# Prologue rework: one semaphore per weight-load DMA, and a new order for the weight loads, layer norms, projections and first-window attention ahead of the main loop

A Trainium2 kernel in raw Bass for eight cores, reviewed for correctness before it was run.

## The reference

~~~python
import numpy as np
import jax
import jax.numpy as jnp
def _softmax(x, axis=-1):
    return jax.nn.softmax(x, axis=axis)
def _gelu(x):
    return jax.nn.gelu(x, approximate=True)
def _silu(x):
    return jax.nn.silu(x)
def _sigmoid(x):
    return jax.nn.sigmoid(x)
def _layernorm(x, axis=-1, eps=1e-5):
    m = jnp.mean(x, axis=axis, keepdims=True)
    v = jnp.var(x, axis=axis, keepdims=True)
    return (x - m) / jnp.sqrt(v + eps)
def _scatter_add(tgt, idx, src, axis=0):
    return tgt.at[idx].add(src)
def _segment_sum(src, seg, n):
    return jax.ops.segment_sum(src, seg, n)
kernel_name = 'mk_prb_d1_jaxref_1024_a4d800'
def setup_inputs(seed: int = 0):
    np.random.seed(seed)
    _w = jnp.asarray
    def _L0_attn_setup():
        import jax, jax.numpy as jnp
        import numpy as np
        B, S, H = (2, 8192, 1024)
        NUM_HEADS = 16
        HEAD_DIM = H // NUM_HEADS
        KERNEL = 7
        DILATION = 1
        SCALE = 1.0 / np.sqrt(HEAD_DIM)
        key = jax.random.key(seed)
        ks = jax.random.split(key, 9)
        init = 0.02
        return {'hidden_states': jax.random.normal(ks[0], (B, S, H), dtype=jnp.float32), 'w_q': jax.random.normal(ks[1], (H, H), dtype=jnp.float32) * init, 'b_q': jnp.zeros((H,), dtype=jnp.float32), 'w_k': jax.random.normal(ks[2], (H, H), dtype=jnp.float32) * init, 'b_k': jnp.zeros((H,), dtype=jnp.float32), 'w_v': jax.random.normal(ks[3], (H, H), dtype=jnp.float32) * init, 'b_v': jnp.zeros((H,), dtype=jnp.float32), 'w_o': jax.random.normal(ks[4], (H, H), dtype=jnp.float32) * init, 'b_o': jnp.zeros((H,), dtype=jnp.float32)}
    _L0_attn_in = _L0_attn_setup()
    def _L0_ffn_setup():
        import jax, jax.numpy as jnp
        import numpy as np
        EPS = 1e-05
        @jax.custom_vjp
        def ste_quantize(w):
            scale = jnp.maximum(jnp.mean(jnp.abs(w)), EPS)
            return jnp.clip(jnp.round(w / scale), -1.0, 1.0)
        def _ste_fwd(w):
            return (ste_quantize(w), None)
        def _ste_bwd(_, g):
            return (g,)
        ste_quantize.defvjp(_ste_fwd, _ste_bwd)
        key = jax.random.key(seed)
        k1, k2 = jax.random.split(key)
        x = jax.random.normal(k1, (8, 8192, 1024), dtype=jnp.float32)
        weight = jax.random.normal(k2, (1024, 1024), dtype=jnp.float32) * 0.02
        return {'x': x, 'weight': weight}
    _L0_ffn_in = _L0_ffn_setup()
    _d = {
        "L0_attn_hidden_states": _L0_attn_in["hidden_states"],
        "L0_attn_w_q": _L0_attn_in["w_q"],
        "L0_attn_b_q": _L0_attn_in["b_q"],
        "L0_attn_w_k": _L0_attn_in["w_k"],
        "L0_attn_b_k": _L0_attn_in["b_k"],
        "L0_attn_w_v": _L0_attn_in["w_v"],
        "L0_attn_b_v": _L0_attn_in["b_v"],
        "L0_attn_w_o": _L0_attn_in["w_o"],
        "L0_attn_b_o": _L0_attn_in["b_o"],
        "L0_ffn_weight": _L0_ffn_in["weight"],
    }
    _x0 = _d["L0_attn_hidden_states"]
    _d["L0_attn_hidden_states"] = jax.random.normal(jax.random.fold_in(jax.random.key(seed), 1), (2, 16384, 1024), dtype=_x0.dtype)
    del _x0
    return _d
def reference(L0_attn_hidden_states, L0_attn_w_q, L0_attn_b_q, L0_attn_w_k, L0_attn_b_k, L0_attn_w_v, L0_attn_b_v, L0_attn_w_o, L0_attn_b_o, L0_ffn_weight):
    def _L0_attn_ref(hidden_states, w_q, b_q, w_k, b_k, w_v, b_v, w_o, b_o):
        import jax, jax.numpy as jnp
        import numpy as np
        B, S, H = (2, 8192, 1024)
        NUM_HEADS = 16
        HEAD_DIM = H // NUM_HEADS
        KERNEL = 7
        DILATION = 1
        SCALE = 1.0 / np.sqrt(HEAD_DIM)
        b, s, h = hidden_states.shape
        q = hidden_states @ w_q + b_q
        k = hidden_states @ w_k + b_k
        v = hidden_states @ w_v + b_v
        q = q.reshape(b, s, NUM_HEADS, HEAD_DIM).transpose(0, 2, 1, 3)
        k = k.reshape(b, s, NUM_HEADS, HEAD_DIM).transpose(0, 2, 1, 3)
        v = v.reshape(b, s, NUM_HEADS, HEAD_DIM).transpose(0, 2, 1, 3)
        offsets = (jnp.arange(KERNEL) - KERNEL // 2) * DILATION
        idx = jnp.arange(s)[:, None] + offsets[None, :]
        valid = (idx >= 0) & (idx < s)
        idx_c = jnp.clip(idx, 0, s - 1)
        k_win = k[:, :, idx_c, :]
        v_win = v[:, :, idx_c, :]
        scores = jnp.einsum('bhsd,bhskd->bhsk', q, k_win) * SCALE
        scores = jnp.where(valid[None, None], scores, -jnp.inf)
        attn = jax.nn.softmax(scores, axis=-1)
        out = jnp.einsum('bhsk,bhskd->bhsd', attn, v_win)
        out = out.transpose(0, 2, 1, 3).reshape(b, s, h)
        return out @ w_o + b_o
    def _L0_ffn_ref(x, weight):
        import jax, jax.numpy as jnp
        import numpy as np
        EPS = 1e-05
        @jax.custom_vjp
        def ste_quantize(w):
            scale = jnp.maximum(jnp.mean(jnp.abs(w)), EPS)
            return jnp.clip(jnp.round(w / scale), -1.0, 1.0)
        def _ste_fwd(w):
            return (ste_quantize(w), None)
        def _ste_bwd(_, g):
            return (g,)
        ste_quantize.defvjp(_ste_fwd, _ste_bwd)
        w_ternary = ste_quantize(weight)
        scale = jnp.maximum(jnp.mean(jnp.abs(weight)), EPS)
        return jnp.einsum('bsi,oi->bso', x, w_ternary * scale)
    x = L0_attn_hidden_states
    xn = _layernorm(x, axis=-1)
    x = x + _L0_attn_ref(xn, L0_attn_w_q, L0_attn_b_q, L0_attn_w_k, L0_attn_b_k, L0_attn_w_v, L0_attn_b_v, L0_attn_w_o, L0_attn_b_o) + _L0_ffn_ref(xn, L0_ffn_weight)
    return x
~~~

## The kernel before

This version passed the check below.

~~~python
import contextlib
import ml_dtypes
import numpy as np
import concourse.bass as bass
import concourse.mybir as mybir
from concourse.bass_utils import run_bass_kernel_spmd
F32 = mybir.dt.float32
BF16 = mybir.dt.bfloat16
AF = mybir.ActivationFunctionType
ALU = mybir.AluOpType
AX = mybir.AxisListType
H = 1024
NH = 16
NC = 8
OWN = 4096
TQ = 122
KW = 128
NW = 34
BW = 4
NB = (NW + BW - 1) // BW
BQ = BW * TQ
BK = BQ + KW - TQ
NL = 33
NO = OWN // KW
RT = 5
RC = RT * KW
AR = 2 * KW
ROWS = NL * KW
NEG = -1.0e30
def nwin(b):
    return min(BW, NW - BW * b)
def own_rows(i):
    return min(TQ, OWN - TQ * i)
def first_tile(b):
    return BQ * b // KW
def last_tile(b):
    return (TQ * (BW * b + nwin(b)) + KW - TQ - 1) // KW
def out_block(t):
    return min(b for b in range(NB) if first_tile(b) <= t and t + 1 <= last_tile(b))
def out_step(t):
    return (KW * t + KW - 1) // TQ
class Queues:
    def __init__(self):
        self.items = {e: [] for e in ("sync", "gpsimd", "tensor", "vector", "scalar")}
        self.count = {}
        self.point = {}
        self.seen = {e: {} for e in self.items}
    def do(self, eng, f, key=None):
        sem = None
        if key is not None:
            sem = eng
            self.count[sem] = self.count.get(sem, 0) + 1
            self.point[key] = (sem, self.count[sem])
        self.items[eng].append((f, sem, 1))
    def dma(self, eng, slot, f, key):
        self.count[slot] = self.count.get(slot, 0) + 16
        self.point[key] = (slot, self.count[slot])
        self.items[eng].append((f, slot, 16))
    def need(self, eng, *keys):
        for key in keys:
            sem, value = self.point[key]
            if self.seen[eng].get(sem, 0) < value:
                self.seen[eng][sem] = value
                self.items[eng].append((None, sem, value))
def build_program():
    nc = bass.Bass("TRN2", target_bir_lowering=False)
    x_h = nc.dram_tensor("x", [ROWS, H], F32, kind="ExternalInput").ap()
    w_h = {n: nc.dram_tensor(n, [H, H], F32, kind="ExternalInput").ap()
           for n in ("wq", "wk", "wv", "wo", "wft")}
    bias_h = nc.dram_tensor("bias", [128, 24], F32, kind="ExternalInput").ap()
    bo_h = nc.dram_tensor("bo", [128, H], F32, kind="ExternalInput").ap()
    id_h = nc.dram_tensor("idm", [128, 128], BF16, kind="ExternalInput").ap()
    mk_h = nc.dram_tensor("mk", [128, 3 * KW], F32, kind="ExternalInput").ap()
    out_h = nc.dram_tensor("out", [OWN, H], F32, kind="ExternalOutput").ap()
    q = Queues()
    NX, NR, NP = 3, 4, 3
    tile_of = {out_step(t): t for t in range(NO)}
    slots = (["cm", "cb", "ci", "bo"] + [f"{n}{k}" for n in ("wq", "wk", "wv", "wo") for k in range(2)] + [f"x{k}" for k in range(5)] + [f"r{k}" for k in range(NR)]
             + [f"o{k}" for k in range(NR)] + [f"t{k}{j}" for k in range(3) for j in range(RT)] + [f"te{k}" for k in range(2)]
             + [f"f{k}" for k in range(8)])
    with contextlib.ExitStack() as st:
        def sb(name, cols, dt):
            return st.enter_context(nc.sbuf_tensor(name, [128, cols], dt))
        def ps(name, cols=1024, dt=F32):
            return st.enter_context(nc.psum_tensor(name, [128, cols], dt))
        w_b = {n: sb(n + "_b", 8 * H, BF16) for n in ("wq", "wk", "wv", "wo", "wft")}
        xnt = [sb(f"xnt{k}", 8 * RC, BF16) for k in range(3)]
        qt = [sb(f"qt{k}", 8 * BQ + 8, BF16) for k in range(2)]
        kt = [sb(f"kt{k}", 8 * BK, BF16) for k in range(2)]
        v_sb = [sb(f"v{k}", H, BF16) for k in range(2)]
        x_sb = [sb(f"x{k}", H, F32) for k in range(NX)]
        xn = [sb(f"xn{k}", H, BF16) for k in range(2)]
        sm = [sb(f"sm{k}", 8 * KW, F32) for k in range(2)]
        en = [sb(f"en{k}", 8 * KW, BF16) for k in range(2)]
        et2 = sb("et", 2 * H, BF16)
        et = [et2[:, H * k:H * k + H] for k in range(2)]
        idm = sb("idm_sb", 128, BF16)
        att = sb("att", 8 * AR, BF16)
        xr = [sb(f"xr{k}", H, F32) for k in range(NR)]
        brow = sb("brow", H, F32)
        mk = sb("mk_sb", 3 * KW, F32)
        bias = sb("bias_sb", 24, F32)
        bq8 = sb("bq8", 8, F32)
        bvb = sb("bvb", 8 * 128, BF16)
        ones = sb("ones", 128, F32)
        cst = sb("cst", 4, F32)
        bst = [sb(f"bst{k}", 12, F32) for k in range(2)]
        mv = [sb(f"mv{k}", 4, F32) for k in range(2)]
        nmx = [sb(f"nmx{k}", 8, F32) for k in range(2)]
        den = [sb(f"den{k}", 8, F32) for k in range(2)]
        rec = [sb(f"rec{k}", 8, F32) for k in range(2)]
        wab = sb("wab", 16, F32)
        p_p, p_s, p_f = ps("p_p", 512 * NP), ps("p_s"), ps("p_f")
        p_a = ps("p_a", 512)
        p_t = [p_a[:, :].bitcast(BF16), p_f[:, 0:512].bitcast(BF16)]
        wf32 = ([xr[k][:, :] for k in range(NR)]
                + [xnt[2][:, 2 * H * k:2 * H * k + 2 * H].bitcast(F32) for k in range(2)]
                + [et2[:, :].bitcast(F32), att[:, :].bitcast(F32)])
        sems = {n: st.enter_context(nc.semaphore("s_" + n))
                for n in ["sync", "gpsimd", "tensor", "vector", "scalar"] + slots}
        block = st.enter_context(nc.Block())
        def rows_of(b, c, row, n):
            lo = c * RC + row - KW * first_tile(b)
            return xnt[b % 3][:, lo:lo + n]
        def weight_load(n, half, parts=(0, 1)):
            cols = slice(512 * half, 512 * half + 512)
            for k in parts:
                q.dma("gpsimd", f"{n}{half}", lambda e, k=k: e.dma_start(
                    w_b[n][:, 4 * k * H:(4 * k + 4) * H].rearrange("p (c n) -> p c n", c=4, n=H)[:, :, cols],
                    w_h[n][512 * k:512 * k + 512, cols].rearrange("(c p) n -> p c n", c=4, p=128)),
                    ("w", n, half))
        def constant_load():
            q.dma("sync", "cb", lambda e: e.dma_start(bias[:, :], bias_h[:, :]), "bias")
            q.dma("sync", "cm", lambda e: e.dma_start(mk[:, :], mk_h[:, :]), "mk")
        def consts():
            q.do("vector", lambda e: e.memset(ones[:, :], 1.0))
            q.do("vector", lambda e: e.memset(cst[:, 0:1], 1e-5))
            for k in range(2):
                q.do("vector", lambda e, k=k: e.memset(en[k][:, :], 0.0), "en0")
            for k in range(2):
                q.do("vector", lambda e, k=k: e.memset(qt[k][:, 8 * BQ:8 * BQ + 8], 0.0), "qt0")
            q.do("vector", lambda e: e.memset(cst[:, 1:2], -0.5), "cst")
        def bias_forms():
            q.need("vector", "bias")
            q.do("vector", lambda e: e.tensor_scalar_mul(bq8[:, :], bias[:, 0:8], 0.125), "bq8")
            q.do("vector", lambda e: e.tensor_copy(
                bvb[:, :].rearrange("p (c n) -> p c n", c=8, n=128),
                bias[:, 16:24][:, :, None].broadcast_to([128, 8, 128])), "bvb")
        def x_at(r):
            return {3: sm[0], 4: sm[1]}.get(r, x_sb[r % NX])
        def x_load(r):
            if r >= 5:
                q.need("sync", ("xn", {6: 0, 7: 1}.get(r, r - NX)))
            q.dma("sync", f"x{r % 5}", lambda e: e.dma_start(
                x_at(r)[:, :], x_h[KW * r:KW * r + KW, :]), ("x", r))
        def stats(r):
            xs, bs, m = x_at(r), bst[r % 2], mv[r % 2]
            q.need("vector", ("x", r), "cst")
            for k in range(2):
                q.do("vector", lambda e, k=k: e.bn_stats(
                    bs[:, 6 * k:6 * k + 6], xs[:, 512 * k:512 * k + 512]), ("bst", r, k))
            q.need("vector", ("bst", r, 1))
            if r >= 2:
                q.need("vector", ("xn", r - 2))
            q.do("vector", lambda e: e.bn_aggr(m[:, 0:2], bs[:, 0:12]), ("mv", r))
        def rstd(r):
            m = mv[r % 2]
            q.need("scalar", ("mv", r))
            q.do("scalar", lambda e: e.activation(
                m[:, 2:3], m[:, 1:2], AF.Ln, bias=cst[:, 0:1]), ("ln", r))
            q.need("scalar", ("ln", r))
            q.do("scalar", lambda e: e.activation(
                m[:, 3:4], m[:, 2:3], AF.Exp, scale=cst[:, 1:2]), ("rstd", r))
        def normalise(r):
            xs, m, xo = x_at(r), mv[r % 2], xn[r % 2]
            q.need("vector", ("rstd", r))
            if r >= 2:
                q.need("vector", *xn_read[r - 2])
            q.do("vector", lambda e: e.tensor_scalar(
                xo[:, :], xs[:, :], m[:, 0:1], m[:, 3:4], ALU.subtract, ALU.mult), ("xn", r))
        xn_read = {r: [] for r in range(NL)}
        def region_free(eng, b):
            if b == 2:
                q.need(eng, ("ternk", 4), ("ternk", 5))
            if b >= 3:
                t = max(t for t in range(NO) if out_block(t) == b - 3)
                q.need(eng, ("f", t), ("v", BW * (b - 3) + BW - 1), ("qk", b - 3))
        def region_at(b, r):
            lo = KW * (r - first_tile(b))
            return xnt[b % 3][:, :].rearrange("p (c n) -> p c n", c=8, n=RC)[:, :, lo:lo + KW]
        def xn_by_dma(b, r):
            q.need("sync", ("xn", r))
            region_free("sync", b)
            q.dma("sync", f"t{b % 3}{r - first_tile(b)}", lambda e: e.dma_start_transpose(region_at(b, r), xn[r % 2][:, :]),
                  ("xnt", b, r))
            xn_read[r].append(("xnt", b, r))
        t_last = {}
        def xn_by_pe(r, *blocks):
            q.need("tensor", ("xn", r), "idm")
            if r >= 2:
                q.need("tensor", t_last[r - 2])
            for c in range(8):
                q.do("tensor", lambda e, c=c: e.transpose(
                    p_t[r % 2][:, KW * c:KW * c + KW], xn[r % 2][:, 128 * c:128 * c + 128], idm[:, :]),
                    ("txn", r) if c == 7 else None)
            xn_read[r].append(("txn", r))
            for b in blocks:
                q.need("scalar", ("txn", r))
                q.do("scalar", lambda e, b=b: e.copy(
                    region_at(b, r), p_t[r % 2].rearrange("p (c n) -> p c n", c=8, n=KW)), ("xnt", b, r))
                t_last[r] = ("xnt", b, r)
        jobs = [0]
        def next_bank():
            n = jobs[0]
            jobs[0] += 1
            if n >= NP:
                q.need("tensor", ("pev", n - NP))
            return n, p_p[:, 512 * (n % NP):512 * (n % NP) + 512]
        def tiles_of(b):
            return range(first_tile(b), last_tile(b) + 1)
        def q_job(b, c):
            n, bank = next_bank()
            m = TQ * nwin(b)
            q.need("tensor", ("w", "wq", c // 4), *[("xnt", b, r) for r in tiles_of(b)])
            for k in range(8):
                q.do("tensor", lambda e, k=k: e.matmul(
                    bank[:, 0:m],
                    w_b["wq"][:, k * H + 128 * c:k * H + 128 * c + 128],
                    rows_of(b, k, BQ * b + 3, m),
                    start=(k == 0), stop=(k == 7)), ("pj", n) if k == 7 else None)
            q.need("scalar", ("pj", n), "bq8")
            if b >= 2:
                q.need("scalar", ("s", BW * (b - 2) + BW - 1, 1))
            q.do("scalar", lambda e: e.activation(
                qt[b % 2][:, c * BQ:c * BQ + m], bank[:, 0:m], AF.Identity,
                bias=bq8[:, c:c + 1], scale=0.125), ("pev", n))
            q.point[("q", b, c)] = q.point[("pev", n)]
        def k_job(b, c, by="vector"):
            n, bank = next_bank()
            m = TQ * nwin(b) + KW - TQ
            q.need("tensor", ("w", "wk", c // 4), *[("xnt", b, r) for r in tiles_of(b)])
            for k in range(8):
                q.do("tensor", lambda e, k=k: e.matmul(
                    bank[:, 0:m],
                    w_b["wk"][:, k * H + 128 * c:k * H + 128 * c + 128],
                    rows_of(b, k, BQ * b, m),
                    start=(k == 0), stop=(k == 7)), ("pj", n) if k == 7 else None)
            q.point[("qk", b)] = q.point[("pj", n)]
            q.need(by, ("pj", n), "bias")
            if b >= 2:
                q.need(by, ("s", BW * (b - 2) + BW - 1, 1))
            to = kt[b % 2][:, c * BK:c * BK + m]
            if by == "vector":
                q.do("vector", lambda e: e.tensor_scalar(
                    to, bank[:, 0:m], bias[:, 8 + c:9 + c], None, ALU.add), ("pev", n))
            else:
                q.do("scalar", lambda e: e.activation(
                    to, bank[:, 0:m], AF.Identity, bias=bias[:, 8 + c:9 + c]), ("pev", n))
            q.point[("k", b, c)] = q.point[("pev", n)]
        v_open = {}
        def v_job(i, jh):
            b, w = divmod(i, BW)
            n, bank = next_bank()
            q.need("tensor", ("w", "wv", jh), *[("xnt", b, r) for r in tiles_of(b)])
            for k in range(8):
                q.do("tensor", lambda e, k=k: e.matmul(
                    bank, rows_of(b, k, TQ * i, KW),
                    w_b["wv"][:, k * H + 512 * jh:k * H + 512 * jh + 512],
                    start=(k == 0), stop=(k == 7)), ("pj", n) if k == 7 else None)
            if jh == 1:
                q.point[("v", i)] = q.point[("pj", n)]
            v_open[(i, jh)] = (n, bank)
        def v_evict(i, jh):
            n, bank = v_open.pop((i, jh))
            q.need("scalar", ("pj", n))
            if i >= 2:
                q.need("scalar", ("av", i - 2, 1))
            q.do("scalar", lambda e: e.copy(v_sb[i % 2][:, 512 * jh:512 * jh + 512], bank), ("pev", n))
            q.point[("vsb", i, jh)] = q.point[("pev", n)]
        def scores(i, hf):
            b, w = divmod(i, BW)
            q.need("tensor", "qt0")
            for c in range(4 * hf, 4 * hf + 4):
                q.need("tensor", ("q", b, min(c + 1, 7)), ("k", b, c))
            if i >= 1 or hf:
                q.need("tensor", ("sadd", i, 0) if hf else ("sadd", i - 1, 1))
            for c in range(4 * hf, 4 * hf + 4):
                for par in range(2):
                    col = 512 * par + KW * (c % 4)
                    rows = slice(64 * par, 64 * par + 64)
                    q.do("tensor", lambda e, c=c, col=col, rows=rows: e.matmul(
                        p_s[:, col:col + KW],
                        qt[b % 2][rows, c * BQ + w * TQ:c * BQ + w * TQ + KW],
                        kt[b % 2][rows, c * BK + w * TQ:c * BK + w * TQ + KW],
                        start=True, stop=True),
                        ("s", i, hf) if (c % 4 == 3 and par == 1) else None)
        def heads(t, n=TQ):
            return t[0:n, :].rearrange("p (h n) -> p h n", h=8, n=KW)
        def mask_max(i, hf):
            mt = 0 if i == 0 else (2 if i == NW - 1 else 1)
            q.need("vector", ("s", i, hf), "mk")
            if i >= 1:
                q.need("vector", ("en", i - 1, hf))
            q.do("vector", lambda e: e.tensor_tensor(
                heads(sm[hf]), heads(p_s),
                mk[0:TQ, KW * mt:KW * mt + KW][:, None, :].broadcast_to([TQ, 8, KW]),
                ALU.add), ("sadd", i, hf))
            q.need("vector", ("sadd", i, hf))
            if i >= 1:
                q.need("vector", ("exp", i - 1, hf))
            q.do("vector", lambda e: e.tensor_reduce(
                nmx[hf][0:TQ, :], heads(sm[hf]), AX.X, ALU.max, negate=True), ("nmx", i, hf))
        def exps(i, hf, of=range(8)):
            q.need("scalar", ("nmx", i, hf))
            if i >= 1:
                q.need("scalar", ("rec", i - 1, hf))
            for h in of:
                q.do("scalar", lambda e, h=h: e.activation(
                    sm[hf][0:TQ, KW * h:KW * h + KW], sm[hf][0:TQ, KW * h:KW * h + KW], AF.Exp,
                    bias=nmx[hf][0:TQ, h:h + 1], accum_out=den[hf][0:TQ, h:h + 1]),
                    ("exp", i, hf) if h == 7 else None)
        def weights(i, hf):
            q.need("vector", ("exp", i, hf))
            q.do("vector", lambda e: e.reciprocal(rec[hf][0:TQ, :], den[hf][0:TQ, :]), ("rec", i, hf))
            q.need("vector", ("rec", i, hf))
            if i >= 1:
                q.need("vector", ("et", i - 1, hf))
            else:
                q.need("vector", "en0")
            q.do("vector", lambda e: e.tensor_tensor(
                heads(en[hf]), heads(sm[hf]),
                rec[hf][0:TQ, :][:, :, None].broadcast_to([TQ, 8, KW]), ALU.mult), ("en", i, hf))
        def e_transpose(i, hf):
            q.need("sync", ("en", i, hf), ("av", i - 1, hf) if i >= 1 else ("ternk", 6))
            q.dma("sync", f"te{hf}", lambda e: e.dma_start_transpose(
                et[hf].rearrange("p (h n) -> p h n", h=8, n=KW), en[hf][:, :]), ("et", i, hf))
        def att_v(i, hf):
            q.need("tensor", ("et", i, hf), ("vsb", i, hf))
            if i >= 1 or hf:
                q.need("tensor", ("att", i, 0) if hf else ("att", i - 1, 1))
            for c in range(4):
                for par in range(2):
                    col, h = TQ * c, 4 * par + c
                    q.do("tensor", lambda e, c=4 * hf + c, par=par, col=col, h=h: e.matmul(
                        p_a[64 * par:64 * par + 64, col:col + TQ],
                        v_sb[i % 2][:, 128 * c + 64 * par:128 * c + 64 * par + 64],
                        et[hf][:, KW * h:KW * h + TQ],
                        start=True, stop=True), ("av", i, hf) if (c == 3 and par == 1) else None)
        def att_evict(i, hf):
            n = own_rows(i)
            q.need("scalar", ("av", i, hf))
            if i == 0:
                q.need("scalar", ("ternk", 7))
            if TQ * i + n > AR:
                q.need("scalar", ("o", (TQ * i + n - 1 - AR) // KW))
            done = 0
            while done < n:
                at = (TQ * i + done) % AR
                m = min(n - done, AR - at)
                q.do("scalar", lambda e, done=done, at=at, m=m: e.activation(
                    att[:, :].rearrange("p (c n) -> p c n", c=8, n=AR)[:, 4 * hf:4 * hf + 4, at:at + m],
                    p_a[:, 0:4 * TQ].rearrange("p (c n) -> p c n", c=4, n=TQ)[:, :, done:done + m],
                    AF.Copy, scale=wab[:, 13:14]), ("att", i, hf))
                done += m
        def p_out(t):
            return p_s if t == NO - 1 else p_f
        def f_proj(t):
            b = out_block(t)
            acc = p_out(t)
            q.need("tensor", "wft", *[("xnt", b, r) for r in (t, t + 1)])
            if t == NO - 1:
                q.need("tensor", ("sadd", NW - 1, 1))
            elif t >= 1:
                q.need("tensor", ("out", t - 1))
            for k in range(8):
                for jh in range(2):
                    q.do("tensor", lambda e, k=k, jh=jh: e.matmul(
                        acc[:, 512 * jh:512 * jh + 512], rows_of(b, k, KW * t + 3, KW),
                        w_b["wft"][:, k * H + 512 * jh:k * H + 512 * jh + 512],
                        start=(k == 0), stop=False), ("f", t) if (k == 7 and jh == 1) else None)
        def o_proj(t):
            i = out_step(t)
            acc = p_out(t)
            q.need("tensor", ("w", "wo", 0), ("w", "wo", 1), ("att", i, 0))
            order = [(k, jh) for k in range(8) for jh in range(2)]
            if t == NO - 1:
                order = [(k, jh) for kh in range(2) for jh in range(2) for k in range(4 * kh, 4 * kh + 4)]
            for k, jh in order:
                if (k, jh) == (4, 0):
                    q.need("tensor", ("att", i, 1))
                lo = k * AR + KW * t % AR
                q.do("tensor", lambda e, k=k, jh=jh, lo=lo: e.matmul(
                    acc[:, 512 * jh:512 * jh + 512], att[:, lo:lo + KW],
                    w_b["wo"][:, k * H + 512 * jh:k * H + 512 * jh + 512],
                    start=False, stop=(k == 7)), ("oh", t, jh) if k == 7 else None)
            q.point[("o", t)] = q.point[("oh", t, 1)]
        def xr_load(t):
            q.need("sync", ("st", t - NR) if t >= NR else ("ternk", t))
            q.dma("sync", f"r{t % NR}", lambda e: e.dma_start(
                xr[t % NR][:, :], x_h[3 + KW * t:3 + KW * t + KW, :]), ("xr", t))
        def xr_bias(t):
            q.need("gpsimd", ("xr", t), "brow")
            q.do("gpsimd", lambda e: e.tensor_tensor(
                xr[t % NR][:, :], xr[t % NR][:, :], brow[:, :], ALU.add), ("xrb", t))
        def out_add(t):
            q.need("vector", ("o", t), ("xrb", t))
            q.do("vector", lambda e: e.scalar_tensor_tensor(
                xr[t % NR][:, :], p_f[:, :], wab[:, 12:13], xr[t % NR][:, :], ALU.mult, ALU.add),
                ("out", t))
        def store(t):
            q.need("sync", ("out", t))
            q.dma("sync", f"o{t % NR}", lambda e: e.dma_start(
                out_h[KW * t:KW * t + KW, :], xr[t % NR][:, :]), ("st", t))
        def wf_load(k):
            q.dma("sync", f"f{k}", lambda e: e.dma_start(
                wf32[k], w_h["wft"][128 * k:128 * k + 128, :]), ("wf", k))
        def wf_abs(k, by):
            q.need(by, ("wf", k))
            if by == "vector":
                q.do("vector", lambda e: e.tensor_reduce(
                    wab[:, k:k + 1], wf32[k], AX.X, ALU.add, apply_absolute_value=True), ("wabs", k))
            else:
                q.do("scalar", lambda e: e.activation(
                    w_b["wft"][:, k * H:(k + 1) * H], wf32[k], AF.Abs, accum_out=wab[:, k:k + 1]),
                    ("wabs", k))
        def wf_scale():
            q.need("vector", *[("wabs", k) for k in range(8)])
            q.do("vector", lambda e: e.tensor_reduce(
                wab[:, 8:9], wab[:, 0:8], AX.X, ALU.add), "wsum")
            q.need("tensor", "wsum", t_last[7])
            q.do("tensor", lambda e: e.matmul(
                p_f[:, 0:1], ones[:, :], wab[:, 8:9], start=True, stop=True), "wtot")
            q.need("vector", "wtot")
            q.do("vector", lambda e: e.tensor_scalar(
                wab[:, 9:10], p_f[:, 0:1], 1.0 / (H * H), 1e-5, ALU.mult, ALU.max), "wscale")
            q.need("vector", "wscale")
            q.do("vector", lambda e: e.tensor_scalar_mul(wab[:, 12:13], wab[:, 9:10], -1.0), "wneg")
            q.need("vector", "wneg")
            q.do("vector", lambda e: e.reciprocal(wab[:, 13:14], wab[:, 12:13]))
            q.do("vector", lambda e: e.tensor_scalar_mul(wab[:, 10:11], wab[:, 9:10], 0.5))
            q.do("vector", lambda e: e.tensor_scalar_mul(wab[:, 11:12], wab[:, 9:10], -0.5), "wthr")
        def wf_tern(j, k):
            up = w_b["wft"][:, k * H:(k + 1) * H]
            dn = brow[:, 512 * (j % 2):512 * (j % 2) + 512].bitcast(BF16)
            q.need("vector", "wthr")
            if j >= 2:
                q.need("vector", ("tern", j - 2))
            q.do("vector", lambda e: e.tensor_scalar(
                dn, wf32[k], wab[:, 10:11], None, ALU.is_gt), ("wup", k))
            q.need("vector", ("wup", k))
            q.do("vector", lambda e: e.scalar_tensor_tensor(
                up, wf32[k], wab[:, 11:12], dn, ALU.is_lt, ALU.subtract), ("tern", j))
            q.point["wft"] = q.point[("ternk", k)] = q.point[("tern", j)]
        def bias_half(jh):
            n, bank = next_bank()
            q.need("tensor", ("w", "wo", jh), "bvb")
            for k in range(8):
                q.do("tensor", lambda e, k=k: e.matmul(
                    bank, bvb[:, 128 * k:128 * k + 128],
                    w_b["wo"][:, k * H + 512 * jh:k * H + 512 * jh + 512],
                    start=(k == 0), stop=(k == 7)), ("pj", n) if k == 7 else None)
            q.need("vector", ("pj", n), "bo")
            q.do("vector", lambda e: e.tensor_tensor(
                brow[:, 512 * jh:512 * jh + 512], bank, brow[:, 512 * jh:512 * jh + 512],
                ALU.add), ("pev", n))
            q.point["brow"] = q.point[("pev", n)]
        def bias_row():
            bias_half(0)
            bias_half(1)
        x_load(0)
        q.dma("sync", "ci", lambda e: e.dma_start(idm[:, :], id_h[:, :]), "idm")
        for r in (1, 2, 3):
            x_load(r)
        constant_load()
        q.need("gpsimd", ("x", 1))
        weight_load("wq", 0, (0,))
        q.need("gpsimd", ("x", 2))
        weight_load("wq", 0, (1,))
        q.need("sync", ("w", "wq", 0))
        x_load(4)
        consts()
        stats(0)
        rstd(0)
        for r in range(1, 4):
            stats(r)
            normalise(r - 1)
            rstd(r)
            xn_by_pe(r - 1, 0)
        bias_forms()
        normalise(3)
        for r in (5, 6, 7):
            x_load(r)
        q.need("gpsimd", ("x", 6))
        weight_load("wq", 1)
        weight_load("wk", 0)
        weight_load("wk", 1)
        xn_by_pe(3, 0, 1)
        for c in range(4):
            q_job(0, c)
            if c >= 1:
                stats(3 + c)
                rstd(3 + c)
                normalise(3 + c)
            if c >= 2:
                xn_by_pe(2 + c, 1)
        stats(7)
        rstd(7)
        normalise(7)
        xn_by_pe(6, 1)
        xn_by_pe(7, 1)
        q.need("sync", ("w", "wk", 0))
        for k in range(8):
            wf_load(k)
        q.need("gpsimd", ("wf", 5))
        weight_load("wv", 0)
        weight_load("wv", 1)
        weight_load("wo", 0)
        weight_load("wo", 1)
        for r in range(8, 8 + NX):
            x_load(r)
        for k in range(8):
            wf_abs(k, "vector")
        terns = list(enumerate((6, 7, 4, 5, 0, 1, 2, 3)))
        def some_terns(lo, hi):
            for j, k in terns[lo:hi]:
                wf_tern(j, k)
        for b, c in ([(1, c) for c in range(4)] + [(0, c) for c in range(4, 8)]
                     + [(1, c) for c in range(4, 8)]):
            q_job(b, c)
        for c in range(8):
            k_job(0, c, "scalar")
        scores(0, 0)
        mask_max(0, 0)
        k_job(1, 0, "scalar")
        k_job(1, 1, "scalar")
        wf_scale()
        some_terns(0, 2)
        scores(0, 1)
        mask_max(0, 1)
        some_terns(2, 4)
        for c in range(2, 8):
            k_job(1, c, "scalar")
            exps(0, (c - 2) // 3, ((0, 1), (2, 3, 4), (5, 6, 7))[(c - 2) % 3])
            if c == 5:
                weights(0, 0)
                some_terns(4, 6)
        v_job(0, 0)
        v_evict(0, 0)
        v_job(0, 1)
        v_evict(0, 1)
        weights(0, 1)
        e_transpose(0, 0)
        e_transpose(0, 1)
        def stats_of_step(s):
            b = 2 + s // BW
            r = first_tile(b) + 1 + s % BW if b < NB else NL
            return r if b < NB and r <= last_tile(b) else None
        def layer_norm_step(s):
            b, r = 2 + s // BW, stats_of_step(s)
            if r is not None:
                if s == 0:
                    stats(r)
                    rstd(r)
                normalise(r)
                if s % BW == 0:
                    xn_by_dma(b, r - 1)
                xn_by_dma(b, r)
                if r + NX < NL:
                    x_load(r + NX)
        def output_step(s):
            before = tile_of.get(s - 1)
            if before is not None:
                out_add(before)
                store(before)
        for s in range(NW):
            b, w = divmod(s, BW)
            n = s + 1
            t = tile_of.get(s)
            after = stats_of_step(s + 1)
            qk = b >= 1 and b + 1 < NB
            if qk or n == NW:
                output_step(s)
                layer_norm_step(s)
            if qk:
                for c in (2 * w, 2 * w + 1):
                    q_job(b + 1, c)
                    k_job(b + 1, c)
            if n < NW:
                scores(n, 0)
                mask_max(n, 0)
                v_job(n, 0)
                v_evict(n, 0)
                if qk:
                    exps(n, 0)
                v_job(n, 1)
                v_evict(n, 1)
                if not qk:
                    output_step(s)
                scores(n, 1)
                mask_max(n, 1)
                if not qk:
                    layer_norm_step(s)
            if t is not None and t + 2 < NO and t >= 1:
                xr_load(t + 2)
            if t is not None and t >= 1:
                xr_bias(t)
            if after is not None:
                stats(after)
            if qk and n < NW:
                weights(n, 0)
            att_v(s, 0)
            att_evict(s, 0)
            if not qk and n < NW:
                exps(n, 0)
                weights(n, 0)
            if n < NW:
                e_transpose(n, 0)
            if t is not None:
                f_proj(t)
            if s == 0:
                some_terns(6, 8)
            if n < NW:
                exps(n, 1, range(4))
            att_v(s, 1)
            att_evict(s, 1)
            if n < NW:
                exps(n, 1, range(4, 8))
            if after is not None:
                rstd(after)
            if n < NW:
                weights(n, 1)
                e_transpose(n, 1)
            if s == 0:
                q.need("sync", "wft")
                q.dma("sync", "bo", lambda e: e.dma_start(brow[:, :], bo_h[:, :]), "bo")
                for k in range(3):
                    xr_load(k)
            if t == 0:
                bias_row()
                xr_bias(0)
            if t is not None:
                o_proj(t)
        t = NO - 1
        for jh in range(2):
            cols = slice(512 * jh, 512 * jh + 512)
            q.need("vector", ("oh", t, jh), ("xrb", t))
            q.do("vector", lambda e, cols=cols: e.scalar_tensor_tensor(
                xr[t % NR][:, cols], p_out(t)[:, cols], wab[:, 12:13], xr[t % NR][:, cols],
                ALU.mult, ALU.add), ("outh", jh))
            q.need("sync", ("outh", jh))
            q.dma("sync", f"o{t % NR}", lambda e, cols=cols: e.dma_start(
                out_h[KW * t:KW * t + KW, cols], xr[t % NR][:, cols]), ("st", t))
        for t in range(NO - NR, NO):
            q.need("sync", ("st", t))
        def run(e, items):
            for f, sem, n in items:
                if f is None:
                    e.wait_ge(sems[sem], n)
                elif sem is None:
                    f(e)
                else:
                    f(e).then_inc(sems[sem], n)
        @block.sync
        def _(e):
            run(e, q.items["sync"])
        @block.gpsimd
        def _(e):
            run(e, q.items["gpsimd"])
        @block.tensor
        def _(e):
            run(e, q.items["tensor"])
        @block.vector
        def _(e):
            run(e, q.items["vector"])
        @block.scalar
        def _(e):
            run(e, q.items["scalar"])
    return nc
def make_masks(core):
    t = np.arange(128)[:, None]
    j = np.arange(KW)[None, :]
    band = (j >= t) & (j <= t + 6)
    m = np.stack([band, band, band])
    half = NC // 2
    if core % half == 0:
        m[0][:, :3] = False
    if core % half == half - 1:
        m[2][:, OWN + 3 - TQ * (NW - 1):] = False
    add = np.where(m, np.float32(0.0), np.float32(NEG)).astype(np.float32)
    return np.ascontiguousarray(add.transpose(1, 0, 2).reshape(128, 3 * KW))
def kernel(L0_attn_hidden_states, L0_attn_w_q, L0_attn_b_q, L0_attn_w_k, L0_attn_b_k,
           L0_attn_w_v, L0_attn_b_v, L0_attn_w_o, L0_attn_b_o, L0_ffn_weight):
    x = np.ascontiguousarray(np.asarray(L0_attn_hidden_states, dtype=np.float32).reshape(-1, H))
    n_tok = x.shape[0]
    assert n_tok == NC * OWN
    xp = np.concatenate([np.zeros((3, H), np.float32), x,
                         np.zeros((ROWS - OWN - 3, H), np.float32)], axis=0)
    def vec(b):
        return np.asarray(b, np.float32).reshape(8, 128).T
    shared = {
        "wq": np.ascontiguousarray(L0_attn_w_q, dtype=np.float32),
        "wk": np.ascontiguousarray(L0_attn_w_k, dtype=np.float32),
        "wv": np.ascontiguousarray(L0_attn_w_v, dtype=np.float32),
        "wo": np.ascontiguousarray(L0_attn_w_o, dtype=np.float32),
        "wft": np.ascontiguousarray(np.asarray(L0_ffn_weight, np.float32).T),
        "bias": np.ascontiguousarray(np.concatenate(
            [vec(L0_attn_b_q), vec(L0_attn_b_k), vec(L0_attn_b_v)], axis=1)),
        "bo": np.ascontiguousarray(np.broadcast_to(
            np.asarray(L0_attn_b_o, np.float32).reshape(1, H), (128, H))),
    }
    nc = build_program()
    in_maps = []
    for c in range(NC):
        in_maps.append({**shared, "idm": np.eye(128).astype(ml_dtypes.bfloat16), "x": np.ascontiguousarray(xp[c * OWN:c * OWN + ROWS]),
                        "mk": make_masks(c)})
    res = run_bass_kernel_spmd(nc, in_maps, core_ids=list(range(NC)))
    out = np.concatenate([r["out"] for r in res.results], axis=0)
    return out.reshape(2, n_tok // 2, H).astype(np.float32)
~~~

## The change

Each weight half is loaded by two DMAs, and each of these now signals its own semaphore, so that a consumer or a throttle can wait on exactly the part it needs. The start of the kernel is reordered. All of wq is requested as soon as the first x tile lands, block 0's eight q projections run in one stretch with the layer norms of tiles 4 to 7 between them, and block 1's follow. The first window's scores, exponentials and ternary weights are spread among the k projections. Tile 8's statistics move out of the first loop step into the prologue.

~~~diff
--- before.py
+++ after.py
@@ -74,9 +74,9 @@
     out_h = nc.dram_tensor("out", [OWN, H], F32, kind="ExternalOutput").ap()
     q = Queues()
     NX, NR, NP = 3, 4, 3
     tile_of = {out_step(t): t for t in range(NO)}
-    slots = (["cm", "cb", "ci", "bo"] + [f"{n}{k}" for n in ("wq", "wk", "wv", "wo") for k in range(2)] + [f"x{k}" for k in range(5)] + [f"r{k}" for k in range(NR)]
+    slots = (["cm", "cb", "ci", "bo"] + [f"{n}{k}{j}" for n in ("wq", "wk", "wv", "wo") for k in range(2) for j in range(2)] + [f"x{k}" for k in range(5)] + [f"r{k}" for k in range(NR)]
              + [f"o{k}" for k in range(NR)] + [f"t{k}{j}" for k in range(3) for j in range(RT)] + [f"te{k}" for k in range(2)]
              + [f"f{k}" for k in range(8)])
     with contextlib.ExitStack() as st:
         def sb(name, cols, dt):
@@ -124,12 +124,14 @@
             return xnt[b % 3][:, lo:lo + n]
         def weight_load(n, half, parts=(0, 1)):
             cols = slice(512 * half, 512 * half + 512)
             for k in parts:
-                q.dma("gpsimd", f"{n}{half}", lambda e, k=k: e.dma_start(
+                q.dma("gpsimd", f"{n}{half}{k}", lambda e, k=k: e.dma_start(
                     w_b[n][:, 4 * k * H:(4 * k + 4) * H].rearrange("p (c n) -> p c n", c=4, n=H)[:, :, cols],
                     w_h[n][512 * k:512 * k + 512, cols].rearrange("(c p) n -> p c n", c=4, p=128)),
-                    ("w", n, half))
+                    ("w", n, half, k))
+        def weight(n, half):
+            return [("w", n, half, k) for k in range(2)]
         def constant_load():
             q.dma("sync", "cb", lambda e: e.dma_start(bias[:, :], bias_h[:, :]), "bias")
             q.dma("sync", "cm", lambda e: e.dma_start(mk[:, :], mk_h[:, :]), "mk")
         def consts():
@@ -220,9 +222,9 @@
             return range(first_tile(b), last_tile(b) + 1)
         def q_job(b, c):
             n, bank = next_bank()
             m = TQ * nwin(b)
-            q.need("tensor", ("w", "wq", c // 4), *[("xnt", b, r) for r in tiles_of(b)])
+            q.need("tensor", *weight("wq", c // 4), *[("xnt", b, r) for r in tiles_of(b)])
             for k in range(8):
                 q.do("tensor", lambda e, k=k: e.matmul(
                     bank[:, 0:m],
                     w_b["wq"][:, k * H + 128 * c:k * H + 128 * c + 128],
@@ -237,9 +239,9 @@
             q.point[("q", b, c)] = q.point[("pev", n)]
         def k_job(b, c, by="vector"):
             n, bank = next_bank()
             m = TQ * nwin(b) + KW - TQ
-            q.need("tensor", ("w", "wk", c // 4), *[("xnt", b, r) for r in tiles_of(b)])
+            q.need("tensor", *weight("wk", c // 4), *[("xnt", b, r) for r in tiles_of(b)])
             for k in range(8):
                 q.do("tensor", lambda e, k=k: e.matmul(
                     bank[:, 0:m],
                     w_b["wk"][:, k * H + 128 * c:k * H + 128 * c + 128],
@@ -260,9 +262,9 @@
         v_open = {}
         def v_job(i, jh):
             b, w = divmod(i, BW)
             n, bank = next_bank()
-            q.need("tensor", ("w", "wv", jh), *[("xnt", b, r) for r in tiles_of(b)])
+            q.need("tensor", *weight("wv", jh), *[("xnt", b, r) for r in tiles_of(b)])
             for k in range(8):
                 q.do("tensor", lambda e, k=k: e.matmul(
                     bank, rows_of(b, k, TQ * i, KW),
                     w_b["wv"][:, k * H + 512 * jh:k * H + 512 * jh + 512],
@@ -380,9 +382,9 @@
                         start=(k == 0), stop=False), ("f", t) if (k == 7 and jh == 1) else None)
         def o_proj(t):
             i = out_step(t)
             acc = p_out(t)
-            q.need("tensor", ("w", "wo", 0), ("w", "wo", 1), ("att", i, 0))
+            q.need("tensor", *weight("wo", 0), *weight("wo", 1), ("att", i, 0))
             order = [(k, jh) for k in range(8) for jh in range(2)]
             if t == NO - 1:
                 order = [(k, jh) for kh in range(2) for jh in range(2) for k in range(4 * kh, 4 * kh + 4)]
             for k, jh in order:
@@ -452,9 +454,9 @@
                 up, wf32[k], wab[:, 11:12], dn, ALU.is_lt, ALU.subtract), ("tern", j))
             q.point["wft"] = q.point[("ternk", k)] = q.point[("tern", j)]
         def bias_half(jh):
             n, bank = next_bank()
-            q.need("tensor", ("w", "wo", jh), "bvb")
+            q.need("tensor", *weight("wo", jh), "bvb")
             for k in range(8):
                 q.do("tensor", lambda e, k=k: e.matmul(
                     bank, bvb[:, 128 * k:128 * k + 128],
                     w_b["wo"][:, k * H + 512 * jh:k * H + 512 * jh + 512],
@@ -471,13 +473,12 @@
         q.dma("sync", "ci", lambda e: e.dma_start(idm[:, :], id_h[:, :]), "idm")
         for r in (1, 2, 3):
             x_load(r)
         constant_load()
-        q.need("gpsimd", ("x", 1))
-        weight_load("wq", 0, (0,))
-        q.need("gpsimd", ("x", 2))
-        weight_load("wq", 0, (1,))
-        q.need("sync", ("w", "wq", 0))
+        q.need("gpsimd", ("x", 0))
+        weight_load("wq", 0)
+        weight_load("wq", 1)
+        q.need("sync", ("w", "wq", 1, 0))
         x_load(4)
         consts()
         stats(0)
         rstd(0)
@@ -487,69 +488,71 @@
             rstd(r)
             xn_by_pe(r - 1, 0)
         bias_forms()
         normalise(3)
+        xn_by_pe(3, 0, 1)
         for r in (5, 6, 7):
             x_load(r)
-        q.need("gpsimd", ("x", 6))
-        weight_load("wq", 1)
+        q.need("gpsimd", ("x", 5))
         weight_load("wk", 0)
         weight_load("wk", 1)
-        xn_by_pe(3, 0, 1)
-        for c in range(4):
-            q_job(0, c)
-            if c >= 1:
-                stats(3 + c)
-                rstd(3 + c)
-                normalise(3 + c)
-            if c >= 2:
-                xn_by_pe(2 + c, 1)
-        stats(7)
-        rstd(7)
-        normalise(7)
-        xn_by_pe(6, 1)
-        xn_by_pe(7, 1)
-        q.need("sync", ("w", "wk", 0))
+        q.need("sync", ("w", "wk", 0, 0))
         for k in range(8):
             wf_load(k)
         q.need("gpsimd", ("wf", 5))
         weight_load("wv", 0)
         weight_load("wv", 1)
         weight_load("wo", 0)
         weight_load("wo", 1)
+        for c in range(8):
+            q_job(0, c)
+            if c >= 4:
+                stats(c)
+                rstd(c)
+                if c >= 5:
+                    normalise(c - 1)
+                if c >= 6:
+                    xn_by_pe(c - 2, 1)
+        normalise(7)
         for r in range(8, 8 + NX):
             x_load(r)
+        xn_by_pe(6, 1)
+        xn_by_pe(7, 1)
+        for c in range(8):
+            q_job(1, c)
         for k in range(8):
             wf_abs(k, "vector")
+        stats(8)
+        rstd(8)
+        for c in range(4):
+            k_job(0, c, "scalar")
+        scores(0, 0)
+        mask_max(0, 0)
+        for c in range(4):
+            k_job(1, c, "scalar")
+            if c >= 1:
+                exps(0, 0, ((0, 1), (2, 3, 4), (5, 6, 7))[c - 1])
+        for c in range(4, 8):
+            k_job(0, c, "scalar")
+        scores(0, 1)
+        mask_max(0, 1)
+        k_job(1, 4, "scalar")
+        wf_scale()
         terns = list(enumerate((6, 7, 4, 5, 0, 1, 2, 3)))
         def some_terns(lo, hi):
             for j, k in terns[lo:hi]:
                 wf_tern(j, k)
-        for b, c in ([(1, c) for c in range(4)] + [(0, c) for c in range(4, 8)]
-                     + [(1, c) for c in range(4, 8)]):
-            q_job(b, c)
-        for c in range(8):
-            k_job(0, c, "scalar")
-        scores(0, 0)
-        mask_max(0, 0)
-        k_job(1, 0, "scalar")
-        k_job(1, 1, "scalar")
-        wf_scale()
-        some_terns(0, 2)
-        scores(0, 1)
-        mask_max(0, 1)
-        some_terns(2, 4)
-        for c in range(2, 8):
+        weights(0, 0)
+        some_terns(0, 4)
+        for c in range(5, 8):
             k_job(1, c, "scalar")
-            exps(0, (c - 2) // 3, ((0, 1), (2, 3, 4), (5, 6, 7))[(c - 2) % 3])
-            if c == 5:
-                weights(0, 0)
-                some_terns(4, 6)
+            exps(0, 1, ((0, 1), (2, 3, 4), (5, 6, 7))[c - 5])
+        weights(0, 1)
+        some_terns(4, 6)
         v_job(0, 0)
         v_evict(0, 0)
         v_job(0, 1)
         v_evict(0, 1)
-        weights(0, 1)
         e_transpose(0, 0)
         e_transpose(0, 1)
         def stats_of_step(s):
             b = 2 + s // BW
@@ -557,11 +560,8 @@
             return r if b < NB and r <= last_tile(b) else None
         def layer_norm_step(s):
             b, r = 2 + s // BW, stats_of_step(s)
             if r is not None:
-                if s == 0:
-                    stats(r)
-                    rstd(r)
                 normalise(r)
                 if s % BW == 0:
                     xn_by_dma(b, r - 1)
                 xn_by_dma(b, r)
~~~

## The check

The check is the build for the chip, then a run in the instruction-level simulator with its race detector on. The run must end, and the outputs must be finite and agree with the reference within bounds. The ways it can end:

A. it passes
B. a data race: two accesses to the same memory (SBUF, PSUM or DRAM) that nothing orders, a PSUM bank conflict among them
C. a semaphore race: a wait that different increments can meet, or an increment or clear that is not ordered with a wait and can change what the wait sees
D. deadlock or hang: instructions wait on each other for ever, whether the build finds the cycle, the simulator stops, or the run times out
E. NaN or inf turns up in an output or on the way
F. wrong values: finite, but they differ from the reference by more than the check allows
G. a read of memory that was never written or still holds another tile's data, or an access out of bounds
H. the build refuses the kernel: no space, an operand or instruction that the hardware rules do not allow, or a check of the builder such as low-precision accumulation
I. the chip stops the program with an error

## The review, before the run

**Weight semaphores.** `weight_load` now signals `f"{n}{half}{k}"`, and `slots` declares the same 16 names. Each gets one DMA, so its count is 16 and the wait is 16. `weight(n, half)` returns both parts, covering chunks 0-3 and 4-7. All five tensor-side users (`q_job`, `k_job`, `v_job`, `o_proj`, `bias_half`) use it. The two sync throttles name four-part keys that exist by then, so no stale `("w", n, half)` key remains. The total is 63 semaphores against the 256 on the core, of which some are reserved.

**Reused x semaphores.**
- GpSimd waits for `x0` at 16 (tile 0) and at 32 (tile 5).
- Tile 5 raises `x0` only after sync has waited on `("w", "wq", 1, 0)`, which GpSimd issued after its first wait.
- Tile 10 raises it only after sync has waited on `("w", "wk", 0, 0)`, issued after the second wait.
- Tiles 8 and 9 go to `x3` and `x4` after `xn` 5 and 6, when tiles 3 and 4 have been consumed.

**Layer norm order, least trusted.** In the eight-trip loop the vector order is stats 4, stats 5, norm 4, stats 6, norm 5, stats 7, norm 6, then norm 7.
- `mv[r % 2]`: stats 6 needs `xn` 4, issued one trip earlier. Stats 7 needs `xn` 5, and stats 8 needs `xn` 6.
- `bst[r % 2]`: each reuse follows a normalise that waited on `rstd`, and hence on the earlier `bn_aggr`.
- `xn[r % 2]`: norm 6 needs `txn` 4, registered in trip 6. Norm 7 needs `txn` 5, registered in trip 7. The reader lists are complete when read.
- `p_t`: transposes 4 to 7 wait on `t_last[2]` to `t_last[5]`, all present.

**Tile 8.** `stats(8)` and `rstd(8)` now sit after `wf_abs`, and the `s == 0` copy is gone, so they run once. Tile 8 is in `x_sb[2]`, loaded after `xn` 5 and not overwritten until tile 11, which needs `xn` 8. `mv[0]` is next written by stats 10, which also needs `xn` 8.

**First window.**
- `scores(0, 0)` needs q 1-4 and k 0-3. `scores(0, 1)` needs q 5-7 and k 4-7, plus `("sadd", 0, 0)` before rewriting `p_s`. All are queued earlier.
- Each `exps` split covers heads 0-7 once, ending at h = 7 where the key is set.
- `sm[0]` and `sm[1]` held x tiles 3 and 4. Their normalises come earlier on vector than the `mask_max` calls that overwrite them.

**Deadlock.**
- Scalar evicts k(0,0..3), then k(1,0..3) with `exps(0, 0)`, then k(0,4..7), then k(1,4). It asks for `nmx` (0,1) only after k(1,5).
- Vector's `mask_max(0, 1)` needs only the k(0,4..7) evictions, which come before that.
- `rstd(8)` holds scalar behind vector's `wf_abs`, which depends only on sync DMAs.
- GpSimd waits for `x5`, which depends on `wq10` and `xn` 2. Sync then waits for `wk00`, and GpSimd for `wf` 5. This chain has no cycle.

**PSUM.** The eight banks are unchanged. `next_bank` waits on `pev` n-3, and every prologue job sets its `pev` in time. `wf_scale` asks for `t_last[7]` before using `p_f`, which tile 7's transpose shares. `p_a` is first written by `att_v`, after later scalar evictions.

**Borrowed buffers.** `et2` waits on `ternk` 6, `att` on 7, `xnt[2]` on 4 and 5, and `xr` on 0-3. Terns 0-5 finish 6, 7, 4, 5, 0, 1 before the loop, and step 0 finishes 2 and 3 before `xr_load`. `("qk", 0)` and `("qk", 1)` still end at each block's job 7, despite the interleaving.

**Numerics, shapes and operands.** No instruction changes its shapes or dtype. Only order and semaphores move, and with the order the banks that `next_bank` gives.

A 94%, B 2%, C 1%, D 1%, E 0.3%, F 0.7%, G 0.4%, H 0.5%, I 0.1%.

Forecast: A

## The result

The version passed the check. It also gave the right result on a Trainium2 chip.

## An earlier try

An earlier version of this change failed with a semaphore race:

~~~text
SemaphoreRace: SP (I-53) waits for semaphore $110 s_wq1 >= 16, which can be met by Pool (I-492) (incremented it to 16) and also by Pool (I-493) (incremented it to 32): on hardware the wait may pass after either.
~~~

From that version to this one:

~~~diff
--- before.py
+++ after.py
@@ -75,7 +75,7 @@
     q = Queues()
     NX, NR, NP = 3, 4, 3
     tile_of = {out_step(t): t for t in range(NO)}
-    slots = (["cm", "cb", "ci", "bo"] + [f"{n}{k}" for n in ("wq", "wk", "wv", "wo") for k in range(2)] + [f"x{k}" for k in range(5)] + [f"r{k}" for k in range(NR)]
+    slots = (["cm", "cb", "ci", "bo"] + [f"{n}{k}{j}" for n in ("wq", "wk", "wv", "wo") for k in range(2) for j in range(2)] + [f"x{k}" for k in range(5)] + [f"r{k}" for k in range(NR)]
              + [f"o{k}" for k in range(NR)] + [f"t{k}{j}" for k in range(3) for j in range(RT)] + [f"te{k}" for k in range(2)]
              + [f"f{k}" for k in range(8)])
     with contextlib.ExitStack() as st:
@@ -125,10 +125,12 @@
         def weight_load(n, half, parts=(0, 1)):
             cols = slice(512 * half, 512 * half + 512)
             for k in parts:
-                q.dma("gpsimd", f"{n}{half}", lambda e, k=k: e.dma_start(
+                q.dma("gpsimd", f"{n}{half}{k}", lambda e, k=k: e.dma_start(
                     w_b[n][:, 4 * k * H:(4 * k + 4) * H].rearrange("p (c n) -> p c n", c=4, n=H)[:, :, cols],
                     w_h[n][512 * k:512 * k + 512, cols].rearrange("(c p) n -> p c n", c=4, p=128)),
-                    ("w", n, half))
+                    ("w", n, half, k))
+        def weight(n, half):
+            return [("w", n, half, k) for k in range(2)]
         def constant_load():
             q.dma("sync", "cb", lambda e: e.dma_start(bias[:, :], bias_h[:, :]), "bias")
             q.dma("sync", "cm", lambda e: e.dma_start(mk[:, :], mk_h[:, :]), "mk")
@@ -221,7 +223,7 @@
         def q_job(b, c):
             n, bank = next_bank()
             m = TQ * nwin(b)
-            q.need("tensor", ("w", "wq", c // 4), *[("xnt", b, r) for r in tiles_of(b)])
+            q.need("tensor", *weight("wq", c // 4), *[("xnt", b, r) for r in tiles_of(b)])
             for k in range(8):
                 q.do("tensor", lambda e, k=k: e.matmul(
                     bank[:, 0:m],
@@ -238,7 +240,7 @@
         def k_job(b, c, by="vector"):
             n, bank = next_bank()
             m = TQ * nwin(b) + KW - TQ
-            q.need("tensor", ("w", "wk", c // 4), *[("xnt", b, r) for r in tiles_of(b)])
+            q.need("tensor", *weight("wk", c // 4), *[("xnt", b, r) for r in tiles_of(b)])
             for k in range(8):
                 q.do("tensor", lambda e, k=k: e.matmul(
                     bank[:, 0:m],
@@ -261,7 +263,7 @@
         def v_job(i, jh):
             b, w = divmod(i, BW)
             n, bank = next_bank()
-            q.need("tensor", ("w", "wv", jh), *[("xnt", b, r) for r in tiles_of(b)])
+            q.need("tensor", *weight("wv", jh), *[("xnt", b, r) for r in tiles_of(b)])
             for k in range(8):
                 q.do("tensor", lambda e, k=k: e.matmul(
                     bank, rows_of(b, k, TQ * i, KW),
@@ -381,7 +383,7 @@
         def o_proj(t):
             i = out_step(t)
             acc = p_out(t)
-            q.need("tensor", ("w", "wo", 0), ("w", "wo", 1), ("att", i, 0))
+            q.need("tensor", *weight("wo", 0), *weight("wo", 1), ("att", i, 0))
             order = [(k, jh) for k in range(8) for jh in range(2)]
             if t == NO - 1:
                 order = [(k, jh) for kh in range(2) for jh in range(2) for k in range(4 * kh, 4 * kh + 4)]
@@ -453,7 +455,7 @@
             q.point["wft"] = q.point[("ternk", k)] = q.point[("tern", j)]
         def bias_half(jh):
             n, bank = next_bank()
-            q.need("tensor", ("w", "wo", jh), "bvb")
+            q.need("tensor", *weight("wo", jh), "bvb")
             for k in range(8):
                 q.do("tensor", lambda e, k=k: e.matmul(
                     bank, bvb[:, 128 * k:128 * k + 128],
@@ -474,10 +476,8 @@
         constant_load()
         q.need("gpsimd", ("x", 0))
         weight_load("wq", 0)
-        weight_load("wq", 1, (0,))
-        q.point["wq1a"] = q.point[("w", "wq", 1)]
-        weight_load("wq", 1, (1,))
-        q.need("sync", "wq1a")
+        weight_load("wq", 1)
+        q.need("sync", ("w", "wq", 1, 0))
         x_load(4)
         consts()
         stats(0)
@@ -493,11 +493,9 @@
         for r in (5, 6, 7):
             x_load(r)
         q.need("gpsimd", ("x", 5))
-        weight_load("wk", 0, (0,))
-        q.point["wk0a"] = q.point[("w", "wk", 0)]
-        weight_load("wk", 0, (1,))
+        weight_load("wk", 0)
         weight_load("wk", 1)
-        q.need("sync", "wk0a")
+        q.need("sync", ("w", "wk", 0, 0))
         for k in range(8):
             wf_load(k)
         q.need("gpsimd", ("wf", 5))
@@ -512,11 +510,13 @@
                 rstd(c)
                 if c >= 5:
                     normalise(c - 1)
+                if c >= 6:
+                    xn_by_pe(c - 2, 1)
         normalise(7)
         for r in range(8, 8 + NX):
             x_load(r)
-        for r in range(4, 8):
-            xn_by_pe(r, 1)
+        xn_by_pe(6, 1)
+        xn_by_pe(7, 1)
         for c in range(8):
             q_job(1, c)
         for k in range(8):
~~~

## Why

**Weight semaphores: an earlier try decides this.** There, both parts of a weight half raised one semaphore, and sync waited for the first part through `q.point["wq1a"] = q.point[("w", "wq", 1)]`. The tool reported that SP waits for `s_wq1 >= 16`, "which can be met by Pool (I-492) (incremented it to 16) and also by Pool (I-493) (incremented it to 32)".

The Trainium skill's page "DMA: Bandwidth & Descriptors" gives the hardware reason. Each DMA adds to its semaphore from up to 16 engines that finish independently, so two DMAs in flight on one semaphore can fill a count of 16 between them.

The passing version signals `f"{n}{half}{k}"`. Each of the 16 names gets one DMA, so its wait at 16 has one source. Consumers take both parts through `weight(n, half)`.

The version before the change also shared a semaphore between parts. It was safe because every wait asked for the full 32, which neither DMA can supply alone. The slip lay in a new wait at the middle count. The earlier try had a second wait of that shape, on `wk0a`; the message shown names only the first.

**Transposes against normalises.** `normalise(r)` waits on `*xn_read[r - 2]`, read when the Python line runs. Trip c = 6 calls `xn_by_pe(4, 1)`, and trip 7 calls `normalise(6)`, so the wait on `("txn", 4)` exists. Trip 7 then calls `xn_by_pe(5, 1)` ahead of `normalise(7)`.

The earlier try placed all of `xn_by_pe(4..7)` after the loop. By reading, `xn_read[4]` and `xn_read[5]` were then empty when `normalise(6)` and `normalise(7)` used them. Tiles 6 and 7 could overwrite `xn[0]` and `xn[1]` before tiles 4 and 5 were transposed. The tool message does not mention this, and that placement was not run with the semaphores corrected.

**The throttles also order a semaphore.** GpSimd waits for `x0` at 16 (tile 0), and tile 5 raises `x0` again. Tile 5's own guard, `("xn", 2)`, says nothing about GpSimd. What orders the two is `q.need("sync", ("w", "wq", 1, 0))`: GpSimd issues that DMA after its wait, and sync issues tile 5 after its own.

`("w", "wk", 0, 0)` does the same for GpSimd's wait at 32 and tile 10. By reading, dropping either line would leave the GpSimd wait unordered with a later increment (not run).

**Tile 8.** `stats(8)` and `rstd(8)` run once, in the prologue, and the `s == 0` copy is gone. `stats(8)` needs `("xn", 6)` before `bn_aggr` writes `mv[0]`. Stats 10 needs `("xn", 8)` before writing it again, and tile 11's load needs `("xn", 8)` before overwriting `x_sb[2]`.

**First window.** `scores(0, 1)` waits on `("sadd", 0, 0)` before rewriting `p_s`. Scalar asks for `("nmx", 0, 1)` only after the eviction of k(1, 5). The k(0, 4..7) evictions that this maximum needs stand earlier in scalar's queue, so no cycle forms. Asking for it ahead of those evictions would have closed one (not run).

**PSUM sharing.** `p_t[1]` is the first half of `p_f`. Tensor waits for the copy of tile 7's transpose in `q_job(1, 0)`, which keeps the `wtot` matmul behind it; `q.need("tensor", "wsum", t_last[7])` asks for it again.

**Not settled.** No guard was removed and run alone, the semaphore split included. The earlier try and the passing version differ in two places, and the message speaks to one of them. Nothing shown tells whether the new order is faster.

## On a chip

A run in the simulator takes one order of DMA completions, while the Trainium skill's page "DMA: Bandwidth & Descriptors" says that a DMA's engines finish independently and that nothing orders DMAs across them. The reported right result on a Trainium2 chip agrees with the pass, but by itself it covers only the orders that occurred there.

## The review in hindsight

The forecast was right. The deciding step is "Each gets one DMA, so its count is 16 and the wait is 16", which is exactly the property the earlier try lacked.

The place named as least trusted, the layer norm order, was also well chosen. "The reader lists are complete when read" checks what the earlier placement of `xn_by_pe` would have broken. The section on reused x semaphores found that the throttle waits also order the two GpSimd waits on `x0`.

One statement is loose: "`p_a` is first written by `att_v`". `p_t[0]` is a bitcast of `p_a`, so the PE transposes of even tiles write it earlier. The conclusion stands, because `att_v(0, 0)` waits on `("vsb", 0, 0)`. That eviction follows the copies of those transposes in scalar's queue.

## What to carry to other kernels

When a change adds a wait on one of several DMAs that share a semaphore, check whether another DMA in flight can meet that count. For a wait at a middle count, check that every later DMA on that semaphore is ordered behind the wait, as tiles 5 and 10 are for the waits on `x0` here, or behind the DMAs that the wait counts; where neither order holds, a semaphore for each DMA is one remedy. For a wait at the total, check that the total counts every DMA that may be in flight on that semaphore. Where a helper builds its waits from a list filled by earlier calls, as `xn_read` is here, moving a call can remove a wait without any error, so trace the list trip by trip. Before dropping a throttle, check whether it also orders a wait with a later increment of the same semaphore.
